# A change to a kernel

A Trainium2 kernel in raw Bass. Each change is traced through the code before it is run; then its result is given, and at the end why.

## The reference

~~~python
import numpy as np
import jax
import jax.numpy as jnp
def _softmax(x, axis=-1):
    return jax.nn.softmax(x, axis=axis)
def _gelu(x):
    return jax.nn.gelu(x, approximate=True)
def _silu(x):
    return jax.nn.silu(x)
def _sigmoid(x):
    return jax.nn.sigmoid(x)
def _layernorm(x, axis=-1, eps=1e-5):
    m = jnp.mean(x, axis=axis, keepdims=True)
    v = jnp.var(x, axis=axis, keepdims=True)
    return (x - m) / jnp.sqrt(v + eps)
def _scatter_add(tgt, idx, src, axis=0):
    return tgt.at[idx].add(src)
def _segment_sum(src, seg, n):
    return jax.ops.segment_sum(src, seg, n)
kernel_name = 'mk_adj_resnorm_d1_adj_256_496fc5'
def setup_inputs(seed: int = 0):
    np.random.seed(seed)
    _w = jnp.asarray
    def _rec_inputs():
        import jax
        import jax.numpy as jnp
        _gk = jax.random.key(seed)
        x = -0.0005146 + 1 * jax.random.normal(jax.random.fold_in(_gk, 1), (8, 2048, 256), jnp.float32)
        _a = jax.random.bernoulli(jax.random.fold_in(_gk, 2), 0.00390625, (8, 2048, 2048))
        adj = _a.astype(jnp.int32)
        return x, adj
    x, adj = _rec_inputs()
    def _L0_gnn_setup():
        import jax, jax.numpy as jnp
        import numpy as np
        B, N, C, OUT, S = (4, 2048, 256, 256, 25)
        DENSITY = 0.008
        key = jax.random.key(seed)
        kA, kX, kW = jax.random.split(key, 3)
        A = jax.random.bernoulli(kA, DENSITY, (B, N, N)).astype(jnp.int32)
        X = jax.random.normal(kX, (B, N, C), dtype=jnp.float32)
        W = jax.random.normal(kW, (2 * C, OUT), dtype=jnp.float32) * np.float32(1.0 / np.sqrt(2 * C))
        b = jnp.zeros((OUT,), dtype=jnp.float32)
        return {'A': A, 'X': X, 'W': W, 'b': b}
    _L0_gnn_all = _L0_gnn_setup()
    _L0_gnn_in = {k: v for k, v in _L0_gnn_all.items() if k in ('W', 'b', )}
    del _L0_gnn_all
    return {
        "x": x,
        "adj": adj,
        "L0_gnn_W": _L0_gnn_in["W"],
        "L0_gnn_b": _L0_gnn_in["b"],
    }
def reference(x, adj, L0_gnn_W, L0_gnn_b):
    import jax
    import jax.numpy as jnp
    def _L0_gnn_ref(A, X, W, b):
        import jax, jax.numpy as jnp
        import numpy as np
        B, N, C, OUT, S = (4, 2048, 256, 256, 25)
        DENSITY = 0.008
        mask = A != 0
        neg_inf = jnp.float32(-jnp.inf)
        pri = -jnp.arange(N, dtype=jnp.float32)
        scores = jnp.where(mask, pri, neg_inf)
        vals, idx = jax.lax.top_k(scores, S)
        valid = vals > neg_inf
        feats = jax.vmap(lambda x, i: x[i])(X, idx)
        feats = jnp.where(valid[..., None], feats, neg_inf)
        agg = feats.max(axis=2)
        degree = mask.sum(axis=-1)
        agg = jnp.where((degree <= S)[..., None], jnp.maximum(agg, 0.0), agg)
        h = jnp.concatenate([X, agg], axis=-1)
        out = jax.nn.relu(jnp.einsum('bnf,fo->bno', h, W) + b)
        return out
    x = _layernorm(x + _L0_gnn_ref(adj, x, L0_gnn_W, L0_gnn_b), axis=-1)
    return x
_drawn_inputs = setup_inputs
def setup_inputs(seed=0):
    import zlib
    import numpy as np
    out = dict(_drawn_inputs(seed))
    spreads = {'L0_gnn_b': (0.0, 0.1)}
    factors = {}
    for name, (base, spread) in spreads.items():
        noise = np.random.default_rng([zlib.crc32(name.encode()), seed]).standard_normal(out[name].shape)
        drawn = base * np.exp(spread * noise) if base else spread * noise
        out[name] = jnp.asarray(drawn.astype(out[name].dtype))
    for name, factor in factors.items():
        out[name] = (out[name] * factor).astype(out[name].dtype)
    return out
~~~

## The kernel

This version passes the check below. Parts that the changes do not touch are left out, as marked.

~~~python
from contextlib import ExitStack
import concourse.bass as bass
from concourse import mybir
F32 = mybir.dt.float32
F16 = mybir.dt.float16
BF16 = mybir.dt.bfloat16
I32 = mybir.dt.int32
U32 = mybir.dt.uint32
ALU = mybir.AluOpType
ACT = mybir.ActivationFunctionType
AX = mybir.AxisListType
P = 128
S = 25
TOP = 32
NZ = 4
ROUNDS = 3
FAST = 8 * ROUNDS
CH = 256
TG = 8
G = TG * P
HB = TG // 2
AHEAD = 4
RLAG = TG + AHEAD
FLAG = RLAG + TG
ORDER = [4, 0, 7, 1, 6, 2, 5, 3]
BIG = ORDER.index(0)
NGB = 4
NMB = 2
MAIN = 12
OVF = S - MAIN
BASE = 4
DCAP = S + 1
NC = DCAP + 1
SKIP = float(1 << 20)
LOWEST = -3.4028235e38
EPS = 1e-5
COUNTS = list(range(4, MAIN + 1))
def build(nc, x, adj, W, b, out):
    NB, N, C = x.shape
    OUT = W.shape[1]
    NG = NB * N // G
    NCH = N // CH
# ... lines 43 to 49 left out
    with ExitStack() as ctx:
# ... lines 51 to 63 left out
        before = sb("before", [P, P], F16)
# ... lines 65 to 73 left out
        cand = sb("cand", [P, TG, NCH, 8], F16)
        rest = sb("rest", [P, 2, NCH * 8], F16)
        top = sb("top", [P, TG, TOP], F16)
        crowded = sb("crowded", [P, TG + 1], F16)
        crowded_i = sb("crowded_i", [1, TG + 1], I32)
        found = sb("found", [P, TG, TOP], F16)
        deg = sb("deg", [P, TG], F32)
        inclass = sb("inclass", [P, TG, NC], F16)
        above = sb("above", [P, TG, NC], F16)
        above_sum = sb("above_sum", [P, NC], F16)
        picked = sb("picked", [P, TG, NC], F32)
        pos = sb("pos", [P, TG], F32)
        to_sorted = sb("to_sorted", [P, TG, G], F16)
        missing = sb("missing", [P, TG, S], F32)
        minus = sb("minus", [P, TG, S], F32)
        lists = sb("lists", [P, TG, S + 1], I32)
        floor = sb("floor", [P, TG], F32)
# ... lines 91 to 93 left out
        nbr = [sb(f"nbr{i}", [P, MAIN, C], F32) for i in range(NGB)]
# ... lines 95 to 112 left out
        crowd_ps = ps_pos[0:1, 0:TG + 1]
        place_ps = ps_rank[:, 0:TG * NC].rearrange("p (t c) -> p t c", t=TG)
        list_ps = ps_rank[:, 0:TG * (S + 1)].rearrange("p (t s) -> p t s", t=TG)
# ... lines 116 to 129 left out
        s_top = sem("s_top")
        s_rest = sem("s_rest")
        s_crowd = sem("s_crowd")
        s_crowd_i = sem("s_crowd_i")
        s_redo = sem("s_redo")
        s_deg = sem("s_deg")
        s_class = sem("s_class")
        s_pos = sem("s_pos")
# ... lines 138 to 141 left out
        s_max = sem("s_max")
        s_over = sem("s_over")
        s_agg = sem("s_agg")
# ... lines 145 to 149 left out
        s_crowd_mm = sem("s_crowd_mm")
        s_rank_mm = sem("s_rank_mm")
        s_list_mm = sem("s_list_mm")
# ... lines 153 to 156 left out
        s_gather = [sem(f"s_gather{i}") for i in range(NGB)]
        s_over_in = [sem(f"s_over_in{i}") for i in range(2)]
        NH = G // 512
        REDO = 2 * (TOP // 8) - 1
        PARTS = {0: (0, TG - AHEAD + 1), AHEAD - 1: (TG - AHEAD + 1, TG)}
        FIRST = [a for a, _ in PARTS.values()]
        BODIES = (TG - 1 + FLAG + 4) // TG
        def others(t):
            return t - (t > BIG)
        def wait(eng, s, value):
            if not isinstance(value, int) or value > 0:
                eng.wait_ge(s, value)
        def hold(eng, s, value):
            if not isinstance(value, int):
                value = eng.to_reg(value)
            eng.wait_ge(s_const, 2)
            wait(eng, s, value)
        def live(g):
            return not isinstance(g, int) or 0 <= g < NG
        def lagged(k, i, lag):
            d, t = divmod(i - lag, TG)
            return k + d, t
# ... lines 179 to 185 left out
        def due(k, i, step):
            d, at = divmod(step, TG)
            return k - d if i == at and live(k - d) else None
        block = ctx.enter_context(nc.Block())
        @block.sync
        def _(sp):
            sp.dma_start(w_sb[:], W_v).then_inc(s_w, 16)
            sp.dma_start(b_sb[:], b.rearrange("(a n) -> a n", a=1)).then_inc(s_w, 16)
            def load_adj(g):
                for t in range(TG):
                    wait(sp, s_mask, g * TG + t + 1 - NMB)
# ... lines 197 to 201 left out
        def _(pool):
# ... lines 203 to 209 left out
            pool.iota(class_deg[:], [[-1, NC]], base=DCAP, channel_multiplier=0,
# ... lines 211 to 222 left out
            pool.affine_select(out=before[:], in_=ones[:], compare_op=ALU.is_gt, fill=0.0, base=0,
                               pattern=[[1, P]], channel_multiplier=-1).then_inc(s_const, 1)
            def gather(dst, t, slot, s):
                pool.indirect_dma_start(
                    out=dst, out_offset=None, in_=x_rows,
                    in_offset=bass.IndirectOffsetOnAxis(ap=lists[:, t, slot:slot + 1], axis=0),
                    bounds_check=NB * N - 1, oob_is_err=False).then_inc(s, 16)
            def main_slots(t, slot, degree):
                if slot == MAIN:
                    return
                with pool.If(degree > slot):
                    gather(nbr[t % NGB][:, slot, :], t, slot, s_gather[t % NGB])
                    main_slots(t, slot + 1, degree)
                with pool.Else():
                    pool.inc_swdge_sem([s_gather[t % NGB]], [16 * (MAIN - slot)])
            def over_slots(t, slot, degree):
                o = over[t != BIG]
                s = s_over_in[t != BIG]
                end = slot + 4 if slot + 8 <= S else S
                for j in range(slot, end):
                    gather(o[:, j - MAIN, :], t, j, s)
                if end < S:
                    with pool.If(degree > end):
                        over_slots(t, end, degree)
                    with pool.Else():
                        pool.inc_swdge_sem([s], [16 * (S - end)])
            def gathers(g):
                for t in range(TG):
                    if t in FIRST:
                        hold(pool, s_list, 3 * (len(PARTS) * g + FIRST.index(t) + 1))
                    degree = pool.value_load(lists[0:1, t, S:S + 1], min_val=0, max_val=DCAP)
                    hold(pool, s_zero, g * TG + t + 1)
                    for slot in range(BASE):
                        gather(nbr[t % NGB][:, slot, :], t, slot, s_gather[t % NGB])
                    main_slots(t, BASE, degree)
                    with pool.If(degree > MAIN):
                        if t == BIG:
                            hold(pool, s_over, 3 * ((g - 1) * TG + t + 1))
                        elif t > 0:
                            hold(pool, s_over, 3 * (g * TG + t - (t - 1 == BIG)))
                        else:
                            hold(pool, s_over, 3 * g * TG)
                        over_slots(t, MAIN, degree)
                        if t != BIG:
                            hold(pool, s_over_in[1], 16 * OVF * (g * (TG - 1) + others(t) + 1))
                    with pool.Else():
                        pool.inc_swdge_sem([s_over_in[t != BIG]], [16 * OVF])
            gathers(0)
            with pool.Fori(1, NG) as g:
                gathers(g)
        @block.scalar
        def _(act):
            act.wait_ge(s_const, 1)
            act.activation(sd[:, 0, :], eps[:], ACT.Sqrt).then_inc(s_sd, 1)
            def load_x(g, h, used):
                wait(act, s_z, used)
                act.dma_start(x_sb[h][:], x_v[g, h]).then_inc(s_x[h], 16)
            def store_y(g, h):
                act.wait_ge(s_y, g * TG + HB * (h + 1))
                act.dma_start(out_v[g, h], y_sb[h][:]).then_inc(s_store[h], 16)
            def make_mask(g, t):
                u = g * TG + t
                act.wait_ge(s_adj[t % NMB], 16 * (g * (TG // NMB) + t // NMB + 1))
                wait(act, s_score, u + 1 - NMB)
                act.activation(mask[:, t % NMB, :], adj_sb[:, t % NMB, :].bitcast(U32),
                               ACT.Sign).then_inc(s_mask, 1)
            def copy_posrow(g):
                for n in range(NH):
                    act.wait_ge(s_pos_mm, g * NH + n + 1)
                    if n == 0:
                        wait(act, s_back, g * TG)
                    act.activation(posrow[:, n * 512:(n + 1) * 512], ps_pos[:], ACT.Copy).then_inc(s_posrow, 1)
            def copy_aggT(g):
                act.wait_ge(s_back_mm, (g + 1) * TG)
                wait(act, s_y_mm, g * TG)
                for c in range(KC):
                    act.activation(aggT[:, c, :], ps_agg[:, c, :], ACT.Copy).then_inc(s_aggT, 1)
            def copy_xT(g, t):
                u = g * TG + t
                act.wait_ge(s_xT_mm, u + 1)
                wait(act, s_y_mm, u)
                act.activation(xT[:], xT_ps, ACT.Copy).then_inc(s_xT, 1)
            def clear(g, t):
                wait(act, s_max, g * TG + t + 1 - NGB)
                act.activation(nbr[t % NGB][:], zeros[:].unsqueeze(2).to_broadcast([P, MAIN, C]),
                               ACT.Copy).then_inc(s_zero, 1)
            def deviation(g, t):
                act.wait_ge(s_mv, g * TG + t + 1)
                act.activation(sd[:, t % NZ, :], meanvar[:, t % NZ, 1:2], ACT.Sqrt,
                               bias=eps[:]).then_inc(s_sd, 1)
            def normalise(g, t):
                u = g * TG + t
                act.wait_ge(s_rstd, 2 * (u + 1))
                act.activation(y_sb[t // HB][:, t % HB, :], y_sb[t // HB][:, t % HB, :], ACT.Identity,
                               bias=shift[:, t % NZ, :], scale=rstd[:, t % NZ, :]).then_inc(s_y, 1)
            def body(k):
                for i in range(TG):
                    if live(k):
                        make_mask(k, i)
                    for h in range(2):
                        g = due(k, i, FLAG - 3 + h * HB)
                        if g is not None:
                            load_x(g, h, (g - 1) * TG + (h + 1) * HB)
# ... lines 326 to 340 stand in the diff
            act.wait_ge(s_sd, 1)
            run(act, body)
            for h in range(2):
                act.wait_ge(s_store[h], 16 * NG)
        @block.tensor
        def _(pe):
            pe.wait_ge(s_const, 2)
            pe.wait_ge(s_ident, 1)
            pe.wait_ge(s_w, 32)
            def crowd(g):
                pe.wait_ge(s_crowd, 3 * (g + 1))
                wait(pe, s_posrow, NH * g)
                pe.matmul(crowd_ps, ones[:, 0:1], crowded[:], start=True, stop=True).then_inc(s_crowd_mm, 1)
            def rank(g):
                pe.wait_ge(s_class, 3 * (g + 1))
                wait(pe, s_list, 3 * len(PARTS) * g)
                for t in range(TG):
                    pe.matmul(place_ps[:, t, :], before[:], inclass[:, t, :], start=True, stop=False)
                    for e in range(t):
                        pe.matmul(place_ps[:, t, :], ones[:], inclass[:, e, :], start=False, stop=False)
                    mm = pe.matmul(place_ps[:, t, :], ones[:], above_sum[:], start=False, stop=True)
                mm.then_inc(s_rank_mm, 1)
            def sort_lists(g):
                pe.wait_ge(s_perm, g + 1)
                for o in range(TG):
                    for t in range(TG):
                        mm = pe.matmul(list_ps[:, o, :], to_sorted[:, t, ORDER[o] * P:(ORDER[o] + 1) * P],
                                       top[:, t, 0:S + 1], start=(t == 0), stop=(t == TG - 1))
                mm.then_inc(s_list_mm, 1)
            def pos_rows(g, n):
                pe.wait_ge(s_diag, g + 1)
                wait(pe, s_posrow, g * NH + n)
                pe.matmul(ps_pos[:], ones[:], posdiag[:, 4 * n:4 * n + 4, :],
                          start=True, stop=True).then_inc(s_pos_mm, 1)
            def bring_back(g, t):
                u = g * TG + t
                if t == 0:
                    wait(pe, s_aggT, KC * g)
                pe.wait_ge(s_agg, u + 1)
                pe.wait_ge(s_back, u + 1)
                for c in range(KC):
                    for n in range(NH):
                        mm = pe.matmul(ps_agg[:, c, n * 512:(n + 1) * 512], agg[:, t % 2, c * P:(c + 1) * P],
                                       from_sorted[:, t % 2, n * 512:(n + 1) * 512],
                                       start=(t == 0), stop=(t == TG - 1))
                mm.then_inc(s_back_mm, 1)
            def linear(g, t):
                u = g * TG + t
                wait(pe, s_z, u)
                y = ps_y[:, 0:OUT]
                pe.matmul(y, onesf[0:1, :], b_sb[:], start=True, stop=False)
                if t == 0:
                    pe.wait_ge(s_aggT, KC * (g + 1))
                for c in range(KC):
                    pe.matmul(y, aggT[:, c, t * P:(t + 1) * P], w_sb[:, KC + c, :], start=False, stop=False)
                pe.wait_ge(s_xT, u + 1)
                for c in range(KC):
                    mm = pe.matmul(y, xT[:, c, :], w_sb[:, c, :], start=False, stop=(c == KC - 1))
                mm.then_inc(s_y_mm, 1)
            def transpose_x(g, t):
                pe.wait_ge(s_x[t // HB], 16 * (g + 1))
                wait(pe, s_xT, g * TG + t)
                for c in range(KC):
                    mm = pe.transpose(xT_ps[:, c, :], x_sb[t // HB][:, t % HB, c * P:(c + 1) * P], identf[:])
                mm.then_inc(s_xT_mm, 1)
            def body(k):
                for i in range(TG):
# ... lines 408 to 427 stand in the diff
            dve.wait_ge(s_const, 2)
            dve.tensor_copy(identf[:], ident[:]).then_inc(s_ident, 1)
            def scores(g, t):
                u = g * TG + t
                dve.wait_ge(s_mask, u + 1)
                dve.tensor_tensor(score[:, t, :], mask[:, t % NMB, :], score_of[:], ALU.mult).then_inc(s_score, 1)
            def chunk(g, t, c):
                u = g * TG + t
                if c == 0:
                    hold(dve, s_score, u + 1)
                ins = dve.max(cand[:, t, c, :], score[:, t, c * CH:(c + 1) * CH])
                if c == NCH - 1:
                    ins.then_inc(s_cand, 1)
            def top_step(g, t, n):
                u = g * TG + t
                r = n // 2
                src = rest[:, (r - 1) % 2, :] if r else cand[:, t].rearrange("p c e -> p (c e)")
                best = top[:, t, 8 * r:8 * r + 8]
                if n % 2 == 0:
                    if r == 0:
                        hold(dve, s_cand, u + 1)
                    else:
                        hold(dve, s_rest, (ROUNDS - 1) * u + r)
                    dve.max(best, src).then_inc(s_top, 1)
# ... lines 452 to 464 stand in the diff
                for r in range(TOP // 8):
                    best = top[:, t, 8 * r:8 * r + 8]
                    dve.max(best, src).then_inc(s_redo, 1)
                    n = n + 1
                    hold(dve, s_redo, n)
                    if r < TOP // 8 - 1:
                        left = to_sorted[:, 2 * (r % 2):2 * (r % 2) + 2, :].rearrange("p a n -> p (a n)")
                        dve.match_replace(left, best, src, 0.0).then_inc(s_redo, 1)
                        n = n + 1
                        hold(dve, s_redo, n)
                        src = left
            def search_crowded(g):
                hold(dve, s_crowd_i, g + 1)
                any_crowded = dve.value_load(crowded_i[0:1, TG:TG + 1], min_val=0, max_val=P * N)
                with dve.If(any_crowded > 0):
                    for t in range(TG):
                        tile_crowded = dve.value_load(crowded_i[0:1, t:t + 1], min_val=0, max_val=P * N)
                        with dve.If(tile_crowded > 0):
                            search_again(g, t)
                        with dve.Else():
# ... lines 485 to 496 stand in the diff
                dve.tensor_tensor(above[:], d, c, ALU.is_gt).then_inc(s_class, 1)
                dve.tensor_tensor(inclass[:], d, c, ALU.is_equal).then_inc(s_class, 1)
                dve.wait_ge(s_class, 3 * g + 2)
# ... lines 500 to 510 stand in the diff
                    ins = dve.tensor_scalar(to_sorted[:, t, :], column_of[:], pos[:, t:t + 1], None, ALU.is_equal)
                ins.then_inc(s_perm, 1)
            def write_lists(g, a, e):
# ... lines 514 to 519 stand in the diff
                dve.scalar_tensor_tensor(out=minus[:, a:e, :], in0=list_ps[:, a:e, 0:S], scalar=-1.0,
                                         in1=missing[:, a:e, :], op0=ALU.mult, op1=ALU.add).then_inc(s_list, 1)
                dve.wait_ge(s_list, n + 2)
                dve.tensor_scalar(lists[:, a:e, 0:S], minus[:, a:e, :], table_end[:, bass.ds(g, 1)], None,
                                  ALU.add).then_inc(s_list, 1)
            def diagonals(g):
                wait(dve, s_pos_mm, NH * g)
                dve.tensor_tensor(posdiag[:], ident[:].unsqueeze(1).to_broadcast([P, TG, P]),
                                  pos[:].unsqueeze(2).to_broadcast([P, TG, P]), ALU.mult).then_inc(s_diag, 1)
            def back_onehots(g, t):
                if t == 0:
                    dve.wait_ge(s_posrow, NH * (g + 1))
                wait(dve, s_back_mm, g * TG + t - 1)
                dve.tensor_scalar(from_sorted[:, t % 2, :], posrow[:], place_of[:, t:t + 1], None,
# ... lines 534 to 548 stand in the diff
                a = agg[:, t % 2, :]
                slots_max(agg_over[:], o, n).then_inc(s_over, 1)
                hold(dve, s_over, 3 * u + 1)
                dve.memset(o[:, 0:n, :], 0.0).then_inc(s_over, 1)
                dve.tensor_tensor(a, a, agg_over[:], ALU.max).then_inc(s_over, 1)
                hold(dve, s_over, 3 * u + 3)
# ... lines 555 to 563 stand in the diff
                        over_max(g, t, OVF)
# ... lines 565 to 571 stand in the diff
                dve.wait_ge(s_max, u + 1)
                dve.tensor_scalar(agg[:, t % 2, :], agg[:, t % 2, :], floor[:, t:t + 1], None,
                                  ALU.max).then_inc(s_agg, 1)
            def residual(g, t):
                u = g * TG + t
                wait(dve, s_y, u + 1 - NZ)
                if t % HB == 0:
                    wait(dve, s_store[t // HB], 16 * g)
                dve.wait_ge(s_x[t // HB], 16 * (g + 1))
                dve.wait_ge(s_y_mm, u + 1)
                dve.scalar_tensor_tensor(out=y_sb[t // HB][:, t % HB, :], in0=ps_y[:, 0:OUT], scalar=0.0,
                                         in1=x_sb[t // HB][:, t % HB, :], op0=ALU.max, op1=ALU.add).then_inc(s_z, 1)
            def statistics(g, t):
                dve.wait_ge(s_z, g * TG + t + 1)
                dve.bn_stats(stats[:], y_sb[t // HB][:, t % HB, :]).then_inc(s_stats, 1)
            def aggregate(g, t):
                hold(dve, s_stats, g * TG + t + 1)
                dve.bn_aggr(meanvar[:, t % NZ, :], stats[:]).then_inc(s_mv, 1)
            def scale(g, t):
                dve.wait_ge(s_sd, g * TG + t + 2)
                dve.reciprocal(rstd[:, t % NZ, :], sd[:, t % NZ, :]).then_inc(s_rstd, 1)
            def shift_of(g, t):
# ... lines 594 to 673 stand in the diff
    import numpy as _np
    import concourse.bacc as _bacc
    from concourse import mybir as _mybir
    from concourse.bass_utils import run_bass_kernel_spmd as _run
    nc = _bacc.Bacc("TRN2", target_bir_lowering=False, num_devices=1)
    arrays, args = {}, []
    for name in _INS:
        a = _np.ascontiguousarray(inputs[name])
        arrays[f"in_{name}"] = a
        args.append(nc.dram_tensor(f"in_{name}", a.shape, _mybir.dt.from_np(a.dtype), kind="ExternalInput").ap())
    out = nc.dram_tensor("out", inputs["x"].shape, F32, kind="ExternalOutput").ap()
    build(nc, *args, out)
    r = _run(nc, [arrays], core_ids=[0])
    return r.results[0]["out"]
~~~

## The check

Each version is built for the chip and then run in the instruction-level simulator with its race detector on. The run must end, and the outputs must be finite and agree with the reference within bounds. A version can fail by a data race, a semaphore race, a deadlock, NaN or inf, wrong values, a read of memory that it has not written, or a refusal by the build. The simulator fills memory that was never written with NaN and refuses most reads of bytes that still belong to an earlier tile. The race detector takes semaphore waits and drains, with what follows from them, as order. Queue order serves between TensorE's matmuls and transposes, except in the row-tile case below; on another engine it does not order a compute instruction's write after an earlier compute instruction's read, whatever the distance. It also counts as data races, when nothing orders them, two engines on one PSUM bank and 32-partition quadrant, reads included; two matmuls from different row tiles of one tiling mode into one bank and quadrant; and two Pool instructions in which different Q7 cores both read or both write the same 16 partitions, the cores being counted from each operand's start partition. A wait on an engine's compute instruction covers its earlier compute instructions. Most reads of SBUF or PSUM bytes last written under another tensor's name are refused, padding included.

## Change 1, to the kernel above

~~~diff
--- before.py
+++ after.py
@@ -326,15 +326,15 @@
                     g = due(k, i, FLAG)
                     if g is not None:
                         copy_aggT(g)
-                    g = due(k, i, RLAG)
-                    if g is not None:
-                        copy_posrow(g)
                     for h in range(2):
                         g = due(k, i, FLAG + 3 + (h + 1) * HB)
                         if g is not None:
                             store_y(g, h)
-                    for stage, lag in ((copy_xT, FLAG), (deviation, FLAG + 2), (normalise, FLAG + 3),
-                                       (clear, RLAG - NGB)):
+                    for stage, lag in ((deviation, FLAG + 2), (normalise, FLAG + 3), (clear, RLAG - NGB),
+                                       (copy_xT, FLAG)):
+                        g = due(k, i, RLAG - 1)
+                        if stage is clear and g is not None:
+                            copy_posrow(g)
                         g, t = lagged(k, i, lag)
                         if live(g):
                             stage(g, t)
@@ -408,20 +408,17 @@
                     if i == 0 and live(k - 1):
                         rank(k - 1)
                         sort_lists(k - 1)
-                    g = due(k, i, RLAG)
+                    g = due(k, i, RLAG - 1)
                     if g is not None:
-                        for n in range(1, NH):
+                        pe.wait_ge(s_crowd_i, g + 1)
+                        for n in range(NH):
                             pos_rows(g, n)
                     for stage, lag in ((bring_back, RLAG), (linear, FLAG), (transpose_x, FLAG - 1)):
                         g, t = lagged(k, i, lag)
                         if live(g):
                             stage(g, t)
-                    g = due(k, i, RLAG - 1)
-                    if g is not None:
-                        pe.wait_ge(s_crowd_i, g + 1)
-                        pos_rows(g, 0)
-                if live(k):
-                    crowd(k)
+                        if i == TG - 1 and stage is bring_back and live(k):
+                            crowd(k)
             run(pe, body)
         @block.vector
         def _(dve):
@@ -452,13 +449,16 @@
                 else:
                     hold(dve, s_top, ROUNDS * u + r + 1)
                     dve.match_replace(rest[:, r % 2, :], best, src, 0.0).then_inc(s_rest, 1)
-            def count_crowded(g):
-                hold(dve, s_top, ROUNDS * (g + 1) * TG)
-                dve.tensor_reduce(crowded[:, 0:TG], cand[:, :, :, 7], AX.X, ALU.max).then_inc(s_crowd, 1)
-                dve.wait_ge(s_crowd, 3 * g + 1)
-                dve.tensor_tensor(crowded[:, 0:TG], crowded[:, 0:TG], top[:, :, FAST - 1], ALU.max).then_inc(s_crowd, 1)
-                dve.wait_ge(s_crowd, 3 * g + 2)
-                dve.tensor_reduce(crowded[:, TG:TG + 1], crowded[:, 0:TG], AX.X, ALU.max).then_inc(s_crowd, 1)
+            def count_crowded(g, n):
+                if n == 0:
+                    dve.tensor_reduce(crowded[:, 0:TG], cand[:, :, :, 7], AX.X, ALU.max).then_inc(s_crowd, 1)
+                elif n == 1:
+                    dve.wait_ge(s_top, ROUNDS * (g + 1) * TG)
+                    dve.wait_ge(s_crowd, 3 * g + 1)
+                    dve.tensor_tensor(crowded[:, 0:TG], crowded[:, 0:TG], top[:, :, FAST - 1], ALU.max).then_inc(s_crowd, 1)
+                else:
+                    dve.wait_ge(s_crowd, 3 * g + 2)
+                    dve.tensor_reduce(crowded[:, TG:TG + 1], crowded[:, 0:TG], AX.X, ALU.max).then_inc(s_crowd, 1)
             def search_again(g, t):
                 src = score[:, t, :]
                 n = g * TG * REDO + t * REDO
@@ -485,12 +485,16 @@
                             dve.sem_inc(s_redo, REDO)
                 with dve.Else():
                     dve.sem_inc(s_redo, TG * REDO)
+            def degrees(g, n):
+                if n == 0:
+                    dve.tensor_scalar(found[:], top[:], 0.0, None, ALU.is_gt).then_inc(s_deg, 1)
+                elif n == 1:
+                    dve.wait_ge(s_deg, 3 * g + 1)
+                    dve.tensor_reduce(deg[:], found[:], AX.X, ALU.add).then_inc(s_deg, 1)
+                else:
+                    dve.wait_ge(s_deg, 3 * g + 2)
+                    dve.tensor_scalar(top[:, :, S], deg[:], float(DCAP), None, ALU.min).then_inc(s_deg, 1)
             def classes(g):
-                dve.tensor_scalar(found[:], top[:], 0.0, None, ALU.is_gt).then_inc(s_deg, 1)
-                dve.wait_ge(s_deg, 3 * g + 1)
-                dve.tensor_reduce(deg[:], found[:], AX.X, ALU.add).then_inc(s_deg, 1)
-                dve.wait_ge(s_deg, 3 * g + 2)
-                dve.tensor_scalar(top[:, :, S], deg[:], float(DCAP), None, ALU.min).then_inc(s_deg, 1)
                 dve.wait_ge(s_deg, 3 * g + 3)
                 d = top[:, :, S:S + 1].to_broadcast([P, TG, NC])
                 c = class_deg[:].unsqueeze(1).to_broadcast([P, TG, NC])
@@ -500,11 +504,13 @@
                 with nc.allow_low_precision(reason="counts up to TG"):
                     dve.tensor_reduce(above_sum[:], above[:].rearrange("p t c -> p c t"), AX.X,
                                       ALU.add).then_inc(s_class, 1)
-            def places(g):
-                dve.wait_ge(s_rank_mm, g + 1)
-                dve.tensor_tensor(picked[:], inclass[:], place_ps, ALU.mult).then_inc(s_pos, 1)
-                dve.wait_ge(s_pos, 2 * g + 1)
-                dve.tensor_reduce(pos[:], picked[:], AX.X, ALU.add).then_inc(s_pos, 1)
+            def places(g, n):
+                if n == 0:
+                    dve.wait_ge(s_rank_mm, g + 1)
+                    dve.tensor_tensor(picked[:], inclass[:], place_ps, ALU.mult).then_inc(s_pos, 1)
+                else:
+                    dve.wait_ge(s_pos, 2 * g + 1)
+                    dve.tensor_reduce(pos[:], picked[:], AX.X, ALU.add).then_inc(s_pos, 1)
             def sort_onehots(g):
                 dve.wait_ge(s_pos, 2 * g + 2)
                 for t in range(TG):
@@ -514,6 +520,7 @@
                 n = 3 * (len(PARTS) * g + FIRST.index(a))
                 dve.wait_ge(s_list_mm, g + 1)
                 dve.tensor_scalar(missing[:, a:e, :], list_ps[:, a:e, 0:S], 0.0, SKIP, ALU.is_equal, ALU.mult).then_inc(s_list, 1)
+                wait(dve, s_agg, (g - 1) * TG + e)
                 dve.tensor_scalar(floor[:, a:e], list_ps[:, a:e, S], float(S), LOWEST, ALU.is_gt, ALU.mult)
                 dve.tensor_copy(lists[:, a:e, S], list_ps[:, a:e, S])
                 dve.wait_ge(s_list, n + 1)
@@ -534,15 +541,18 @@
                                   ALU.is_equal).then_inc(s_back, 1)
             def slots_max(out, buf, n):
                 return dve.tensor_reduce(out, buf[:, 0:n, :].rearrange("p s c -> p c s"), AX.X, ALU.max)
-            def main_max(t, counts, degree):
+            def load_degree(g, t):
+                return dve.value_load(lists[0:1, t, S:S + 1], min_val=0, max_val=DCAP)
+            def main_max(g, t, counts, degree):
                 if len(counts) == 1:
+                    dve.wait_ge(s_gather[t % NGB], 16 * MAIN * (g * (TG // NGB) + t // NGB + 1))
                     slots_max(agg[:, t % 2, :], nbr[t % NGB], counts[0]).then_inc(s_max, 1)
                     return
                 m = len(counts) // 2
                 with dve.If(degree > counts[m - 1]):
-                    main_max(t, counts[m:], degree)
+                    main_max(g, t, counts[m:], degree)
                 with dve.Else():
-                    main_max(t, counts[:m], degree)
+                    main_max(g, t, counts[:m], degree)
             def over_max(g, t, n):
                 u = g * TG + t
                 o = over[t != BIG]
@@ -555,9 +565,8 @@
             def tile_max(g, t, degree):
                 u = g * TG + t
                 hold(dve, s_back_mm, u - 1)
-                hold(dve, s_gather[t % NGB], 16 * MAIN * (g * (TG // NGB) + t // NGB + 1))
                 with dve.If(degree > MAIN):
-                    main_max(t, [MAIN], degree)
+                    main_max(g, t, [MAIN], degree)
                     hold(dve, s_over_in[t != BIG], 16 * OVF * (g + 1 if t == BIG else g * (TG - 1) + others(t) + 1))
                     hold(dve, s_max, u + 1)
                     with dve.If(degree > MAIN + 8):
@@ -565,7 +574,7 @@
                     with dve.Else():
                         over_max(g, t, 8)
                 with dve.Else():
-                    main_max(t, COUNTS, degree)
+                    main_max(g, t, COUNTS, degree)
                     dve.sem_inc(s_over, 3)
             def tile_floor(g, t):
                 u = g * TG + t
@@ -594,80 +603,119 @@
                 dve.wait_ge(s_rstd, 2 * (g * TG + t) + 1)
                 dve.scalar_tensor_tensor(out=shift[:, t % NZ, :], in0=meanvar[:, t % NZ, 0:1], scalar=-1.0,
                                          in1=rstd[:, t % NZ, :], op0=ALU.mult, op1=ALU.mult).then_inc(s_rstd, 1)
+            def do(stage, step, *more):
+                if live(step[0]):
+                    return stage(*step, *more)
+            def first_step(k):
+                x, e = (k, 0), lagged(k, 0, RLAG)
+                z, v = lagged(k, 0, FLAG + 1), lagged(k, 0, FLAG + 2)
+                ranked = live(k - 1)
+                if ranked:
+                    dve.wait_ge(s_crowd_mm, k)
+                    dve.tensor_copy(crowded_i[:], crowd_ps).then_inc(s_crowd_i, 1)
+                do(back_onehots, e)
+                if ranked:
+                    search_crowded(k - 1)
+                    degrees(k - 1, 0)
+                do(scale, v)
+                if ranked:
+                    degrees(k - 1, 1)
+                do(shift_of, v)
+                if ranked:
+                    degrees(k - 1, 2)
+                    classes(k - 1)
+                do(scores, x)
+                degree = do(load_degree, e)
+                if ranked:
+                    places(k - 1, 0)
+                do(chunk, x, 0)
+                if ranked:
+                    places(k - 1, 1)
+                do(chunk, x, 1)
+                if ranked:
+                    sort_onehots(k - 1)
+                do(tile_max, e, degree)
+                do(chunk, x, 2)
+                do(residual, z)
+                do(chunk, x, 3)
+                do(tile_floor, e)
+                do(statistics, z)
+                if ranked:
+                    write_lists(k - 1, *PARTS[0])
+                do(aggregate, z)
+                for c in range(4, NCH):
+                    do(chunk, x, c)
+            def middle_step(k, i):
+                x, b, e = (k, i), (k, i - 1), lagged(k, i, RLAG)
+                z, v = lagged(k, i, FLAG + 1), lagged(k, i, FLAG + 2)
+                if i == 1 and live(k):
+                    wait(dve, s_list_mm, k)
+                    dve.memset(top[:, :, FAST:TOP], 0.0)
+                do(scores, x)
+                degree = do(load_degree, e)
+                do(back_onehots, e)
+                do(chunk, x, 0)
+                do(top_step, b, 0)
+                do(tile_max, e, degree)
+                do(top_step, b, 1)
+                do(chunk, x, 1)
+                do(top_step, b, 2)
+                do(residual, z)
+                do(tile_floor, e)
+                do(scale, v)
+                do(top_step, b, 3)
+                do(chunk, x, 2)
+                do(statistics, z)
+                do(shift_of, v)
+                do(top_step, b, 4)
+                do(chunk, x, 3)
+                do(aggregate, z)
+                for c in range(4, NCH):
+                    do(chunk, x, c)
+                if i in PARTS and live(k - 1):
+                    write_lists(k - 1, *PARTS[i])
+                g = due(k, i, RLAG - 2)
+                if g is not None:
+                    diagonals(g)
+            def last_step(k):
+                x, b, e = (k, TG - 1), (k, TG - 2), lagged(k, TG - 1, RLAG)
+                z, v = lagged(k, TG - 1, FLAG + 1), lagged(k, TG - 1, FLAG + 2)
+                do(scores, x)
+                degree = do(load_degree, e)
+                do(top_step, b, 0)
+                do(chunk, x, 0)
+                do(top_step, b, 1)
+                do(chunk, x, 1)
+                do(top_step, b, 2)
+                do(chunk, x, 2)
+                do(top_step, b, 3)
+                do(chunk, x, 3)
+                do(top_step, b, 4)
+                for c in range(4, NCH):
+                    do(chunk, x, c)
+                do(back_onehots, e)
+                do(top_step, x, 0)
+                do(tile_max, e, degree)
+                do(top_step, x, 1)
+                do(residual, z)
+                do(top_step, x, 2)
+                do(tile_floor, e)
+                do(top_step, x, 3)
+                do(statistics, z)
+                do(top_step, x, 4)
+                do(scale, v)
+                for n in range(3):
+                    if live(k):
+                        count_crowded(k, n)
+                    if n == 0:
+                        do(aggregate, z)
+                    if n == 1:
+                        do(shift_of, v)
             def body(k):
-                for i in range(TG):
-                    rg, rt = lagged(k, i, RLAG)
-                    zg, zt = lagged(k, i, FLAG + 1)
-                    ng, nt = lagged(k, i, FLAG + 2)
-                    X, E, Z, V = live(k), live(rg), live(zg), live(ng)
-                    R = i == 0 and live(k - 1)
-                    B = i > 0 and X
-                    g = due(k, i, RLAG - 1)
-                    if g is not None:
-                        diagonals(g)
-                    if R:
-                        dve.wait_ge(s_crowd_mm, k)
-                        dve.tensor_copy(crowded_i[:], crowd_ps).then_inc(s_crowd_i, 1)
-                        if E:
-                            back_onehots(rg, rt)
-                        search_crowded(k - 1)
-                        classes(k - 1)
-                    if i == 1 and X:
-                        wait(dve, s_list_mm, k)
-                        dve.memset(top[:, :, FAST:TOP], 0.0)
-                    if X:
-                        scores(k, i)
-                    if E:
-                        degree = dve.value_load(lists[0:1, rt, S:S + 1], min_val=0, max_val=DCAP)
-                    if E and not R:
-                        back_onehots(rg, rt)
-                    if X:
-                        chunk(k, i, 0)
-                    if B:
-                        top_step(k, i - 1, 0)
-                    if E:
-                        tile_max(rg, rt, degree)
-                    if B:
-                        top_step(k, i - 1, 1)
-                    if R:
-                        places(k - 1)
-                    if Z:
-                        residual(zg, zt)
-                    if X:
-                        chunk(k, i, 1)
-                    if E:
-                        tile_floor(rg, rt)
-                    if B:
-                        top_step(k, i - 1, 2)
-                    if R:
-                        sort_onehots(k - 1)
-                    if V:
-                        scale(ng, nt)
-                    if X:
-                        chunk(k, i, 2)
-                    if Z:
-                        statistics(zg, zt)
-                    if B:
-                        top_step(k, i - 1, 3)
-                    if X:
-                        chunk(k, i, 3)
-                    if V:
-                        shift_of(ng, nt)
-                    if Z:
-                        aggregate(zg, zt)
-                    if X:
-                        chunk(k, i, 4)
-                    if B:
-                        top_step(k, i - 1, 4)
-                    if X:
-                        for c in range(5, NCH):
-                            chunk(k, i, c)
-                    if i in PARTS and live(k - 1):
-                        write_lists(k - 1, *PARTS[i])
-                if live(k):
-                    for n in range(2 * ROUNDS - 1):
-                        top_step(k, TG - 1, n)
-                    count_crowded(k)
+                first_step(k)
+                for i in range(1, TG - 1):
+                    middle_step(k, i)
+                last_step(k)
             run(dve, body)
 _INS = ["x", "adj", "L0_gnn_W", "L0_gnn_b"]
 def kernel(**inputs):
~~~

### Trace

1. Constants: TG=8, RLAG=12, FLAG=20, NG=16, NH=2, PARTS={0:(0,5), 3:(5,8)}. Step i of body k is global step 8k+i. The hunks:
- ScalarE: `copy_posrow` moves from i=4 to i=3, just before `clear`; `copy_xT` goes last. Touches `ps_pos`, `posrow`, `s_posrow`, `s_back`.
- TensorE: both `pos_rows` move to the head of i=3; `crowd(k)` moves between `bring_back` and `linear` at i=7.
- `count_crowded` is split; the `s_top` wait moves to n=1.
- `degrees` is split from `classes`; `places` is split in two.
- `write_lists` gains a wait on `s_agg`.
- The `s_gather` wait moves from `tile_max` (two hunks) into the leaves of `main_max`.
- The VectorE body becomes `first_step`, `middle_step`, `last_step`; `diagonals` is due at step 10.

2. Does i=3 close a cycle? In body g+1 TensorE now runs `pos_rows(g,0)` and `pos_rows(g,1)` before `bring_back(g-1,7)`.
- `s_crowd_i >= g+1` comes from `first_step(g+1)`.
- `s_diag >= g+1` comes from the end of `middle_step(k,2)`, since `divmod(10,8)=(1,2)`.
- `pos_rows(g,1)` waits `s_posrow >= 2g+1`. `copy_posrow` at n=0 waits `s_back >= 8g`, that is `back_onehots(g-1,7)`; `divmod(3-12,8)=(-2,7)` places it in VectorE step 3.
- Before it VectorE needs only mask (k,3), which ScalarE makes first, and `s_back_mm >= 8(g-1)+6`, from TensorE step 1.
- Before `copy_posrow` ScalarE runs `store_y`, `deviation` and `normalise`, which need `aggregate` and `shift_of` of step 2 or earlier.
For g=0 the `s_back` value is 0 and is skipped; for g=15 it is 120, met in body 16. The chain runs forward only.

3. Does `copy_xT` behind `clear` block? `clear` at step n handles tile n-8 and waits `s_max >= n-11`, the `tile_max` of tile n-12 at the same VectorE step. That `tile_max` needs `s_back_mm` from step n-2 and gathers that follow the `clear` of step n-4. `linear` of step n then gets `s_xT`. `residual` (lag 21) of step n waits only for `linear` of step n-1, so VectorE never waits on the delayed copy within its step.

4. Does `crowd(k)` ahead of `linear` at i=7 block? It waits `s_crowd >= 3(k+1)`, the end of `last_step`. That step needs `linear` of step 6 for `residual`, and `deviation` of ScalarE step 7 for `scale`. `deviation` precedes `clear` and `copy_xT` and needs `aggregate` of step 6. `store_y` due at 31 waits for `normalise` of tile 7, done at step 30. Nothing that `last_step` waits for depends on `linear` of step 7. The new `if` is outside `if live(g)`, so `crowd(0)` is issued in body 0, where `bring_back` is not live.

5. The `ps_pos` bank. Order per group: `crowd(g)` writes; VectorE copies after `s_crowd_mm >= k`; `pos_rows(g,0)` follows `pe.wait_ge(s_crowd_i, g + 1)`; ScalarE reads after `s_pos_mm`; `pos_rows(g,1)` waits for that read; `crowd(g+1)` waits `s_posrow >= 2(g+1)`. The Trainium skill, "PSUM — Partial Sum Buffer", warns that two engines on one bank and quadrant collide even as readers; here the ScalarE read follows the VectorE read through `s_crowd_i` and `s_pos_mm`. The PSUM allocations are in lines left out.

6. `count_crowded` at n=0 reads `cand[:, :, :, 7]` with no wait of its own. Is `cand` complete? `top_step(x,0)` earlier in `last_step` does `hold(dve, s_cand, u + 1)` for tile 7, whose increment is on chunk 7, and that covers all earlier chunks. Its write to `crowded` follows the previous `crowd` read through `s_crowd_mm` in `first_step`. At n=1, `s_top >= 24(g+1)` is exactly 3 maxes times 8 tiles. Closed.

7. `rest` in `last_step`, where tiles 6 and 7 follow closely. Tile 7 at n=1 writes `rest[:,0]`, last read by tile 6 at n=3; it holds `s_top` on its own n=0 max, issued after those reads. At n=3 it writes `rest[:,1]`, read by tile 6 at n=4, and holds on its n=2 max. The counts, 3 on `s_top` and 2 on `s_rest` per tile, keep their tile order.

8. `first_step` against TensorE i=0, which runs `rank` and `sort_lists` before `bring_back`. `classes`, `places` and `sort_onehots` all come before `tile_max`. `back_onehots(k-2,4)` needs `s_back_mm >= 8(k-2)+3`, from step 6 of the previous body. `scale` needs `deviation` of ScalarE step 0, which needs the `aggregate` in `last_step`. `degrees(0)` reads `top` after the `s_top` wait of step 6 and the `s_redo` holds. `scores(k,0)` overwrites `score[:,0]` after the `s_deg` waits that follow `search_crowded`. `sort_lists` writes `ps_rank` after `s_perm`, which follows `dve.wait_ge(s_pos, 2 * g + 2)`.

9. The new wait in `write_lists`. For g=k-1 and e=5 the value is 8(k-2)+5, the `tile_floor(k-2,4)` issued two calls earlier. For e=8 at i=3 it is `tile_floor(k-2,7)` of that step. For g=0 the values are -3 and 0, both skipped as integers; `run` is left out. The wait can be met and orders the `floor` write after its last read. `lists[:,0:5]` is rewritten after `tile_max(k-2,4)`, which waits for the gathers that read it.

10. The moved `s_gather` wait. Every path through `tile_max` ends in one leaf with `len(counts) == 1`, and the leaf waits before `slots_max`. The value is unchanged: tile (0,0) 192, (0,4) 384, (15,7) 192·32=6144. The `s_back_mm` hold that guards `agg` stays ahead of the branches. The wait is now a plain `wait_ge` inside `If` arms; the Trainium skill does not say how such an expression is lowered inside `If` arms.

11. The normalisation ring, NZ=4.
- `statistics` rewrites `stats` after `s_z` of its own step's `residual`, which in all three step forms is issued after the previous `aggregate`.
- `aggregate(u)` and, one step later, `scale(u)` and `shift_of(u)` follow `wait(dve, s_y, u + 1 - NZ)` in `residual(u)`. That covers `normalise(u-4)` and the `s_rstd` chain behind it.
- `deviation(u)` rewrites `sd` after `s_mv >= u+1`, issued three steps after `scale(u-4)`.
- `diagonals` stands at the end of step 2, next to its old place, and keeps its `s_pos_mm` wait.

12. No step found a cycle, a changed count or an unordered access, and no buffer or operand is new. The riskiest new access is the read of `cand` in `count_crowded` at n=0, closed by `hold(dve, s_cand, u + 1)`. Next is the early `copy_posrow`, closed by `wait(act, s_back, g * TG)`. What stays open is the lowering noted in step 10. The forecast is that the version passes.

Verdict before the run: it passes the check (chance of passing: 82 in 100).

### Result

The version passed the check.

## Why change 1 passed

A near version failed with a data race:

~~~text
RaceCondition: Single-core race (core 0)
WRITE(floor) without proper synchronization with prior op READ(floor) which is DVE instruction #301, but this WRITE is only synchronized with DVE instructions through #298.
Prior Instruction I-5850 : DVE TensorScalarPtr wait:S[s_max]>=5 out=[dt.float32@agg_set:[[512, 128], [1, 256]]] in=[dt.float32@agg_set:[[512, 128], [1, 256]], dt.float32@floor_set+4:[[8, 128], [1, 1]]] op0=AluOpType.max reverse0=False op1=AluOpType.bypass reverse1=False apply_transpose=False is_tensor_scalar_addr=False is_scalar_tensor_tensor=False is_tensor_tensor_scan=False negate_second_output=False  update:S[s_agg]++1
[cut]
~~~

From that version to this one:

~~~diff
--- before.py
+++ after.py
@@ -521,4 +521,5 @@
                 dve.wait_ge(s_list_mm, g + 1)
                 dve.tensor_scalar(missing[:, a:e, :], list_ps[:, a:e, 0:S], 0.0, SKIP, ALU.is_equal, ALU.mult).then_inc(s_list, 1)
+                wait(dve, s_agg, (g - 1) * TG + e)
                 dve.tensor_scalar(floor[:, a:e], list_ps[:, a:e, S], float(S), LOWEST, ALU.is_gt, ALU.mult)
                 dve.tensor_copy(lists[:, a:e, S], list_ps[:, a:e, S])
~~~

The weakest place is the rewrite of `floor` in `write_lists`. The check's rule is that queue order on VectorE does not order a compute instruction's write after an earlier compute instruction's read; a semaphore wait that covers the read does.

In the kernel before the change, `tile_floor` was issued ahead of `sort_onehots`. The chain `s_perm`, `sort_lists`, `dve.wait_ge(s_list_mm, g + 1)` therefore covered the read. `first_step` issues `sort_onehots` before `tile_max` and `tile_floor`, so that chain now ends too early.

The message names the reader: I-5850 waits `s_max>=5`, reads `floor_set+4` and increments `s_agg`. That is `tile_floor` of group 0, tile 4, issued in `first_step(2)`. The message is cut before it names the writer. The only printed write of `floor` is the `tensor_scalar` in `write_lists`, and the next one over column 4 is into `floor[:, 0:5]` in `write_lists(1, 0, 5)`. The write was synchronised only through #298, and the read is #301.

The added line `wait(dve, s_agg, (g - 1) * TG + e)` gives 0·8+5 = 5 there, the increment carried by that read. For e=8 it names `tile_floor` of tile 7, issued earlier in step 3, so both waits can be met.

The Trainium skill, "VectorE: DVE Perf Modes", measures stale data for a read after a write on VectorE; it does not say what a write after a read does. The effect on a chip is not run.

The trace in hindsight. Step 9 decided it: 8(k-2)+5 is right, and the wait orders the `floor` write after its last read. The trace did not see that moving `sort_onehots` ahead of `tile_floor` made the wait necessary, and step 12 ranked the `cand` read as riskiest instead.

Step 3 is false in "waits only for `linear` of step n-1": `residual` also waits on `s_y`, `s_store` and `s_x`, all raised in earlier steps, so the conclusion stands.

Step 5 rested on left-out PSUM allocations and step 9 on the left-out `run`. The result settles the doubt of step 10 for the build and the simulator: a plain `wait_ge` inside `If` arms is accepted.

To carry over. When VectorE calls are reordered in raw Bass, take each buffer that is rewritten per group and find the wait that covered its last read, including chains through another engine. Check that the instruction starting that chain is still issued after the read.
